# A change to a kernel

A Trainium2 kernel in raw Bass. Each change is traced through the code before it is run; then its result is given, and at the end why.

## The inputs

The reference program's inputs, by name, type and shape:

~~~text
x: float32 [6250, 256]
src: int32 [100000]
dst: int32 [100000]
edge_weight: float32 [100000]
L0_gnn_W: float32 [256, 256]
L0_ffn_gate_w: float32 [256, 16]
L0_ffn_gate_b: float32 [16]
L0_ffn_w1: float32 [16, 256, 512]
L0_ffn_b1: float32 [16, 512]
L0_ffn_w2: float32 [16, 512, 256]
L0_ffn_b2: float32 [16, 256]
L0_ffn_gamma: float32 [256]
L0_ffn_beta: float32 [256]
~~~

## The kernel

This version passes the check below. Parts that the changes do not touch are left out, as marked.

~~~python
import math
import concourse.bass as bass
from concourse import mybir
from contextlib import ExitStack
class Chain:
    def __init__(self, engine, done):
        self.engine, self.done, self.base, self.n, self.per, self.turn = engine, done, 0, 0, 0, 0
    def enter(self, turn, per):
        if not self.per:
            self.base += self.n
        self.turn, self.per, self.n = turn, per, 0
    def leave(self, turns):
        assert self.n == self.per, (self.n, self.per)
        self.base, self.per, self.turn, self.n = self.base + turns * self.per, 0, 0, 0
    def __call__(self, instruction):
        instruction.then_inc(self.done, 1)
        self.n += 1
        self.engine.wait_ge(self.done, self.turn * self.per + (self.base + self.n))
def await_turn(engine, sem, turn, per, value):
    if isinstance(turn, int):
        if per * turn + value > 0:
            engine.wait_ge(sem, per * turn + value)
    else:
        engine.wait_ge(sem, turn * per + value)
def gnn_moe_kernel(nc, x, src, dst, edge_weight, gnn_w, gate_w, gate_b, w1, b1, w2, b2, gamma, beta, out):
    fp32, bf16, i32, u32, i16 = mybir.dt.float32, mybir.dt.bfloat16, mybir.dt.int32, mybir.dt.uint32, mybir.dt.int16
    ALU, ACT, AX = mybir.AluOpType, mybir.ActivationFunctionType, mybir.AxisListType
    ds = bass.ds
    P = 128
    N, D = x.shape
    NE = src.shape[0]
    EX, _, F = w1.shape
    EPS = 1e-5
    NB = D // P
    NW = -(-N // P)
    WB = 7
    WT = NW // WB
    assert WB * WT == NW
    NP = NW * P
    LASTW = N - (NW - 1) * P
    SH = P.bit_length() - 1
    CT = 56
    NC = 14
# ... lines 44 to 50 stand in the diff
    QC = P * KG
    assert 2 * P * SP_ >= P * CT + NW * (RG - 1)
    PIECES = 3
    PARTS = [(0, 4), (4, 14)]
    TB = 14
# ... lines 56 to 62 stand in the diff
    JUNK = GROWS
    FB = F // P
    MAXT = 2 * NP // P + EX
    NWT = MAXT // 2 + 1
    xn2_dram = nc.dram_tensor("xn2_rows", [NP, D], fp32).ap()
    y_dram = nc.dram_tensor("expert_out", [2 * NP + 5 * P, D], fp32).ap()
    xn_dram = nc.dram_tensor("xn_rows", [NP, D], fp32).ap()
    recs_dram = nc.dram_tensor("edge_groups", [GROWS + NC * QC, 2 * RG], fp32).ap()
    ctx = ExitStack()
    with ctx:
        def sb(name, shape, dt):
            return ctx.enter_context(nc.sbuf_tensor(name, shape, dt))
        def bank(name, shape, dt=fp32):
            return ctx.enter_context(nc.psum_tensor(name, shape, dt))
        def sem(name):
            return ctx.enter_context(nc.semaphore(name))
        ones = sb("ones", [P, P], fp32)
        ident = sb("ident", [P, P], fp32)
        iota_i = sb("iota_i", [P, P], i32)
        iota_two = sb("iota_two", [P, 2 * P], fp32)
        iota_f, iota_next = (iota_two[:, h * P:(h + 1) * P] for h in range(2))
        part_i = sb("part_i", [P, 1], i32)
        part_f = sb("part_f", [P, 1], fp32)
        eps = sb("eps", [P, 1], fp32)
        upper = sb("upper", [P, P], bf16)
        ones_b = sb("ones_b", [P, P], bf16)
        nil = sb("nil", [P, D], bf16)
        x1 = sb("x1", [P, NWT, D], fp32)
        rstd2 = sb("rstd2", [P, NWT], fp32)
        shift2 = sb("shift2", [P, NWT], fp32)
        first_w = sb("first_w", [P, NW], fp32)
        second_w = sb("second_w", [P, NW], fp32)
        assert NW * EX <= 4 * D
        raw = x1[:, NW:NW + 4, :].rearrange("p w d -> p (w d)")[:, 0:NW * EX].rearrange("p (w e) -> p w e", e=EX)
        sums2, minus_mean2, squares2 = first_w, shift2[:, 0:NW], rstd2[:, 0:NW]
        gate_sb = sb("gate_sb", [P, NB, EX], fp32)
        gate_bb = sb("gate_bb", [P, EX], fp32)
        b1_cols = sb("b1_cols", [P, EX * FB], fp32)
        gathering = ctx.enter_context(ExitStack())
        def sb(name, shape, dt):
            return gathering.enter_context(nc.sbuf_tensor(name, shape, dt))
        wT = sb("wT", [P, NB, D + EX], fp32)
        tables = sb("tables", [P, 3, TT + GR], fp32)
        dst_i, row_f, wgt_f = tables[:, 0, :].bitcast(i32), tables[:, 1, :], tables[:, 2, :]
        quad_i = sb("quad_i", [1, NW + 1], i32)
        rings_i = sb("rings_i", [1, 1], i32)
        prepare = ctx.enter_context(ExitStack())
        def sb(name, shape, dt):
            return prepare.enter_context(nc.sbuf_tensor(name, shape, dt))
        b1_rows = sb("b1_rows", [EX * FB, P], fp32)
        w_rows = sb("w_rows", [P, NB, D], fp32)
        gate_c = sb("gate_c", [P, NB, EX], fp32)
        src_i = sb("src_i", [P, COLS], i32)
        dst_e = sb("dst_e", [P, COLS], i32)
        wgt_e = sb("wgt_e", [P, COLS], fp32)
        win_i = sb("win_i", [P, COLS], i32)
        low_i = sb("low_i", [P, COLS], i32)
        code = src_i
        row_b, place_b = (low_i[:].bitcast(bf16)[:, h * COLS:(h + 1) * COLS].rearrange("p (c t) -> p c t", t=CT) for h in range(2))
        VALUES = 2 * PIECES
        HB = TB // 2
        assert 3 * (TT + GR) * 4 >= VALUES * COLS * 2
        pieces = tables[:].rearrange("p q e -> p (q e)")[:, 0:VALUES * COLS // 2].bitcast(bf16).rearrange("p (e v b) -> p e v b", v=VALUES, b=2)
        win_b = sb("win_b", [P, CT, NC], bf16)
        iota_w = sb("iota_w", [P, NW, NC], bf16)
        upper_f = sb("upper_f", [P, P], fp32)
        work = sb("work", [P, CT * NW * NC // 2], fp32)
        hot = [work[:, CT * NW * c0 // 2:CT * NW * c1 // 2].bitcast(bf16).rearrange("p (t w c) -> p t w c", t=CT, w=NW) for c0, c1 in PARTS]
        CB = 2
        assert CT % CB == 0
        cum = [sb(f"cum{a}", [P, 2 * CB, NW, c1 - c0], i16) for a, (c0, c1) in enumerate(PARTS)]
        groups = sb("groups", [P, NC, NW], fp32)
        gend = sb("gend", [P, NC, NW], fp32)
        gstart = sb("gstart", [P, NC, NW + 1], fp32)
        cmask = sb("cmask", [P, NC, NW], fp32)
        wmask = sb("wmask", [P, NW, NC], fp32)
        gw = sb("gw", [P, NW, NC], fp32)
        iota_wi = gw[:].bitcast(i32)
        padded = iota_wi.rearrange("p w c -> p (w c)")
        xT = [gw[:].rearrange("p w c -> p (w c)")[:, q * D:(q + 1) * D].rearrange("p (b n) -> p b n", b=NB) for q in range(2)]
        gsum = sb("gsum", [P, NW], fp32)
        wsum = sb("wsum", [P, NW], fp32)
        wend = sb("wend", [P, NW], fp32)
        wstart = sb("wstart", [P, NW], fp32)
        wend_i = sb("wend_i", [1, NW], i32)
        last_i = sb("last_i", [1, NW], i32)
        q_i = sb("q_i", [P, KG], i32)
        q_f = sb("q_f", [P, KG], fp32)
        dest_f = sb("dest_f", [P, KG, NC], fp32)
        dest_i = sb("dest_i", [P, KG, NC], i32)
        slot_i, row_n = (there[:].rearrange("p (t c) -> p t c", t=CT) for there in (win_i, src_i))
        RP, RJ, RM = 3, 2, 3
        place_at = 0
        def again(*shape):
            nonlocal place_at
            size = math.prod(shape)
            place_at += size
            assert place_at <= work.shape[1]
            names = "abcd"[:len(shape)]
            return work[:, place_at - size:place_at].rearrange(f"p ({' '.join(names)}) -> p {' '.join(names)}", **dict(zip(names, shape)))
        rowhot = [again(HB, 2 * P).rearrange("p h r -> p (h r)").bitcast(bf16).rearrange("p (h r b) -> p h r b", h=HB, b=2) for q in range(RP)]
        colhot = [again(HB, SP_).rearrange("p h s -> p (h s)").bitcast(bf16).rearrange("p (h s b) -> p h s b", h=HB, b=2) for q in range(RJ)]
        fields_at = place_at
        fields = [again(HB * VALUES, SP_).rearrange("p h s -> p (h s)").bitcast(bf16).rearrange("p (h v s b) -> p h v s b", h=HB, v=VALUES, b=2) for q in range(RM)]
        by_field = work[:, fields_at:fields_at + TBLK * 2 * P].rearrange("p (b f e) -> p b f e", b=TBLK, f=2)
# ... lines 168 to 176 stand in the diff
        code_i = again(1, TT).bitcast(i32).rearrange("p a t -> p (a t)")
        sums = sb("sums", [P, NW], fp32)
        minus_mean = sb("minus_mean", [P, NW], fp32)
        squares = sb("squares", [P, NW], fp32)
        spent = sb("spent", [P, D], bf16)
        std = sb("std", [P, NW], fp32)
        rstd = sb("rstd", [P, NW], fp32)
        shift = sb("shift", [P, NW], fp32)
        xn = [sb("xn", [P, WB, D], fp32), x1[:, NW:NW + WB, :]]
        zeros = x1[:, NW + WB:NWT, :]
        ZW = GROWS // P * 2 * RG // 4
        assert ZW <= (NWT - NW - WB) * D
        bk = [bank(f"bank{i}", [P, 512]) for i in range(8)]
        sums_at = [[bk[4 + q], bk[2 + q]] for q in range(2)]
        consts = sem("consts")
        pads_set = sem("pads_set")
        src_in = sem("src_in")
        dst_in = sem("dst_in")
        wgt_in = sem("wgt_in")
        w_in = sem("w_in")
        b1_in = sem("b1_in")
        gate_in = sem("gate_in")
        x_in = [sem(f"x_in{t}") for t in range(WT)]
        pool_own = sem("pool_own")
        dve_own = sem("dve_own")
        dve_steps = sem("dve_steps")
        act_steps = sem("act_steps")
        pe_steps = sem("pe_steps")
        pool_steps = sem("pool_steps")
        sp_steps = sem("sp_steps")
        placed = sem("placed")
        rows_set = sem("rows_set")
        code_ready = sem("code_ready")
        left_ready = sem("left_ready")
        pieces_set = sem("pieces_set")
        w_t = sem("w_t")
        b1_turned = sem("b1_turned")
        wT_ready = sem("wT_ready")
        b1_taken = sem("b1_taken")
        gate_summed = sem("gate_summed")
        gate_c_ready = sem("gate_c_ready")
        wg_done = sem("wg_done")
        wg_ready = sem("wg_ready")
        x_turned = sem("x_turned")
        xT_ready = sem("xT_ready")
        x_gated = sem("x_gated")
        raw_kept = sem("raw_kept")
        hot_ready = [sem(f"hot_ready{a}") for a in range(2)]
        totals_ready = [sem(f"totals{a}") for a in range(2)]
        cum_added = sem("cum_added")
        numbered = sem("numbered")
        rowhot_ready = sem("rowhot_ready")
        colhot_ready = sem("colhot_ready")
        fields_ready = sem("fields_ready")
        permuted = sem("permuted")
        recs_ready = sem("recs_ready")
        dest_ready = sem("dest_ready")
        zero_set = sem("zero_set")
        zeroed = sem("zeroed")
        recs_sent = sem("recs_sent")
        rec_rows_in = sem("rec_rows_in")
        fields_parted = sem("fields_parted")
        recs_turned = sem("recs_turned")
        tables_ready = sem("tables_ready")
        act_own = sem("act_own")
        std_ready = sem("std_ready")
        shift_ready = sem("shift_ready")
        xn_ready = sem("xn_ready")
        xn_stored = [sem(f"xn_stored{q}") for q in range(2)]
        BATCHES = NC * NBATCH
        LAG = BATCHES - NW
        assert LAG > 0
        def by_two(columns):
            return columns[:].rearrange("p (e b) -> p e b", b=2)
        with nc.Block() as block:
            @block.sync
            def _(sp):
                def edges(to, given, there):
                    sp.dma_start(to[0:112, :], given[0:112 * COLS].rearrange("(p e) -> p e", e=COLS)).then_inc(there, 16)
                    sp.dma_start(to[112:P - 1, :], given[112 * COLS:(P - 1) * COLS].rearrange("(p e) -> p e", e=COLS)).then_inc(there, 16)
# ... lines 257 to 282 left out
                g8 = P // RG
# ... lines 284 to 326 left out
            def _(act):
# ... lines 328 to 387 left out
                for b in range(TBLK):
                    m = min(P, TT - b * P)
                    act.activation(by_field[0:m, b, :, :].rearrange("p f (g s) -> p f g s", s=RG),
                                   rec_rows[0:m, b, :, :, :].rearrange("p g f s -> p f g s"), ACT.Copy).then_inc(fields_parted, 1)
            @block.vector
            def _(dve):
# ... lines 394 to 407 left out
                def starts(a):
# ... lines 409 to 413 left out
                    link(v.tensor_scalar(pad, totals, float(RG - 1), None, ALU.add))
                    link(v.tensor_scalar(pad, pad, RG.bit_length() - 1, None, ALU.arith_shift_right))
# ... lines 416 to 420 left out
                    link(v.scalar_tensor_tensor(cum[a][:, 2 * CB - 1, :, :], gstart[:, c0:c1, 0:NW].rearrange("p c w -> p w c"), float(RG),
# ... lines 422 to 453 left out
                def destinations():
# ... lines 455 to 475 left out
                    tile_shift = (P // RG).bit_length() - 1
# ... lines 477 to 479 left out
                    link(v.tensor_scalar(rings_i[:], last_i[:, NW - 1:NW], float(GR), None, ALU.add))
                    v.tensor_scalar(rings_i[:], rings_i[:], GR.bit_length() - 1, None, ALU.arith_shift_right)
# ... lines 482 to 557 left out
                v.memset(row_f[:, TT:TT + GR], 0.0)
                v.memset(wgt_f[:, TT:TT + GR], 0.0)
                v.memset(dst_i[:, TT:TT + GR], 0)
# ... lines 561 to 630 left out
                        for h in range(2):
                            s = nc.tensor.matmul(sums_at[c % 2][h][:, 0:2 * PIECES * SP_], rowhot[n % RP][:, k // 2, h * P:(h + 1) * P, k % 2],
                                                 fields[n % RM][:, k // 2, :, :, k % 2].rearrange("p v s -> p (v s)"),
                                                 start=b == 0 and k == 0, stop=b == NBATCH - 1 and k == TB - 1)
                    s.then_inc(permuted, 1)
                    if n >= LAG:
                        turn_x(n - LAG)
                    if n > LAG:
                        gate_x(n - LAG - 1)
                gate_x(NW - 1)
                for b in range(TBLK):
                    m = min(P, TT - b * P)
                    pe.wait_ge(fields_parted, b + 1)
                    if b >= 4:
                        pe.wait_ge(tables_ready, b - 3)
                    for f in range(2):
                        s = nc.tensor.transpose(bk[b % 4][:, f * P:f * P + m], by_field[0:m, b, f, :], ident[0:m, 0:m])
                    s.then_inc(recs_turned, 1)
        prepare.close()
        def sb(name, shape, dt):
            return gathering.enter_context(nc.sbuf_tensor(name, shape, dt))
        PR = GR // 2
        hbuf = sb("hbuf", [P, 1 + PR, 2, D], fp32)
        ix = sb("ix", [P, GR], i32)
        marks = sb("marks", [P, 2, GR], fp32)
        picks = sb("picks", [P, 2, 2, 2 * P], fp32)
        agg = [sb(f"agg{q}", [P, D], fp32) for q in range(2)]
        aggT = [sb(f"aggT{q}", [P, NB, P], fp32) for q in range(2)]
        gathered = [sem(f"gathered{j}") for j in range(PR)]
        ix_set = sem("ix_set")
        marks_set = sem("marks_set")
        pick_ready = sem("pick_ready")
        pair_in = sem("pair_in")
        used = sem("used")
        closed = sem("closed")
        agg_ready = sem("agg_ready")
        agg_turned = sem("agg_turned")
        aggT_ready = sem("aggT_ready")
        projected = sem("projected")
        x1_added = sem("x1_added")
        spent2 = sb("spent2", [P, D], bf16)
        mean2_set = sem("mean2_set")
        squared2 = sem("squared2")
        HALF = GR // 2
        def window_pairs(engine, window):
            for w in range(4):
                window(w, w % 2)
            with engine.Fori(2, NW // 2) as i:
                window(i * 2, 0)
                window(i * 2 + 1, 1)
            window(NW - 1, 0)
        def ring_turns(engine, body):
            rings = engine.value_load(rings_i[0:1, 0:1], min_val=2, max_val=TT // GR)
            body(0)
            with engine.Fori(1, rings) as i:
                body(i)
        with nc.Block() as block:
            @block.sync
            def _(sp):
                def body(i):
                    for j in range(PR):
                        sp.wait_ge(pick_ready, i * PR + (j + 1))
                        if j == 0:
                            sp.sem_inc(sp_steps, 1)
                        sp.wait_ge(gathered[j], i * 32 + 32)
                        sp.sem_inc(pair_in, 1)
                ring_turns(sp, body)
            @block.gpsimd
            def _(pool):
                def body(i):
                    for j in range(PR):
                        if j % (PR // 2) == 0:
                            pool.wait_ge(ix_set, i * 2 + (j // (PR // 2) + 1))
                        await_turn(pool, used, i, PR, j + 1 - PR)
                        pool.sem_inc(pool_steps, 1)
                        for k in range(2):
                            pool.indirect_dma_start(hbuf[:, 1 + j, k, :], None, xn_dram,
                                                    bass.IndirectOffsetOnAxis(ap=ix[:, 2 * j + k:2 * j + k + 1], axis=0)).then_inc(gathered[j], 16)
                ring_turns(pool, body)
            @block.vector
            def _(dve):
                v = nc.vector
                def number(i, h):
                    v.tensor_copy(ix[:, h * HALF:(h + 1) * HALF], dst_i[:, ds(i * GR + h * HALF, HALF)]).then_inc(ix_set, 1)
                def body(i):
                    if isinstance(i, int):
                        number(0, 0)
                        number(0, 1)
                    else:
                        dve.wait_ge(pick_ready, i * PR)
                        dve.sem_inc(dve_steps, 1)
                    v.tensor_copy(marks[:], tables[:, 1:3, ds(i * GR, GR)]).then_inc(marks_set, 1)
                    dve.wait_ge(marks_set, i + 1)
                    dve.sem_inc(dve_steps, 1)
                    for j in range(PR):
                        await_turn(dve, used, i, PR, j - 1)
                        await_turn(dve, pick_ready, i, PR, j - 1)
                        dve.sem_inc(dve_steps, 1)
                        for k in range(2):
                            s = v.tensor_scalar(picks[:, j % 2, k, :], iota_two[:], marks[:, 0, 2 * j + k:2 * j + k + 1],
                                                marks[:, 1, 2 * j + k:2 * j + k + 1], ALU.is_equal, ALU.mult)
                        s.then_inc(pick_ready, 1)
                        if j == 2 and not isinstance(i, int):
                            number(i, 1)
                        if j == PR // 2 + 2:
                            number(i + 1, 0)
                ring_turns(dve, body)
            @block.tensor
            def _(pe):
                def quad(s, q):
                    place = s & (PR - 1)
                    for j in range(2):
                        pe.wait_ge(pair_in, s + j)
                        for k in range(2):
                            m = nc.tensor.matmul(bk[q][:, 0:D], picks[:, j, k, q * P:(q + 1) * P],
                                                 hbuf[:, ds(place + j, 1), k, :].rearrange("p s d -> p (s d)"),
                                                 start=False, stop=False, skip_group_check=True)
                        yield m
                def turn(w, q):
                    pe.wait_ge(agg_ready, w + 1)
                    await_turn(pe, aggT_ready, w, 1, -1)
                    for b in range(NB):
                        s = nc.tensor.transpose(bk[2 + q][:, b * P:(b + 1) * P], agg[q][:, b * P:(b + 1) * P], ident[:])
                    s.then_inc(agg_turned, 1)
                def project(w, q):
                    pe.wait_ge(aggT_ready, w + 1)
                    await_turn(pe, x1_added, w, 1, -1)
                    for b in range(NB):
                        nc.tensor.matmul(bk[4 + q][:, 0:D + EX], aggT[q][:, b, :], wT[:, b, :], start=b == 0, stop=False, skip_group_check=True)
                    nc.tensor.matmul(bk[4 + q][:, D:D + EX], ident[:], raw[:, ds(w, 1), :].rearrange("p w e -> p (w e)"), start=False, stop=False, skip_group_check=True)
                    s = nc.tensor.matmul(bk[4 + q][:, 0:D], ident[:], x1[:, ds(w, 1), :].rearrange("p w d -> p (w d)"), start=False, stop=True, skip_group_check=True)
                    s.then_inc(projected, 1)
                def window(w, q):
                    first = pe.value_load(quad_i[0:1, ds(w, 1)], min_val=1, max_val=TT // 2)
                    end = pe.value_load(quad_i[0:1, ds(w + 1, 1)], min_val=3, max_val=TT // 2)
                    await_turn(pe, agg_ready, w, 1, -1)
                    nc.tensor.matmul(bk[q][:, 0:D], nil[:, 0:P], nil[:], start=True, stop=False, skip_group_check=True)
                    with pe.Fori(first, end, 2) as s:
                        for m in quad(s, q):
                            m.then_inc(used, 1)
                    for m in quad(end, q):
                        pass
                    m.then_inc(closed, 1)
                    if not isinstance(w, int) or w >= 1:
                        turn(w - 1, 1 - q)
                    if not isinstance(w, int) or w >= 2:
                        project(w - 2, q)
                window_pairs(pe, window)
                pe.wait_ge(closed, NW)
                pe.sem_inc(used, PR)
                turn(NW - 1, 0)
                project(NW - 2, 1)
                project(NW - 1, 0)
            @block.scalar
            def _(act):
                def turned(w, q):
                    act.wait_ge(agg_turned, w + 1)
                    await_turn(act, projected, w, 1, -1)
                    act.activation(aggT[q][:], bk[2 + q][:, 0:D].rearrange("p (b n) -> p b n", b=NB), ACT.Copy).then_inc(aggT_ready, 1)
                def added(w, q):
                    here = x1[:, ds(w, 1), :].rearrange("p w d -> p (w d)")
                    act.wait_ge(projected, w + 1)
                    act.activation(here, bk[4 + q][:, 0:D], ACT.Copy, accum_out=sums2[:, ds(w, 1)])
                    act.activation(raw[:, ds(w, 1), :].rearrange("p w e -> p (w e)"), bk[4 + q][:, D:D + EX], ACT.Copy).then_inc(x1_added, 1)
                    act.wait_ge(x1_added, w + 1)
                    act.activation(minus_mean2[:, ds(w, 1)], sums2[:, ds(w, 1)], ACT.Copy, scale=-1.0 / D).then_inc(mean2_set, 1)
                    act.wait_ge(mean2_set, w + 1)
                    act.activation(spent2[:], here, ACT.Square, bias=minus_mean2[:, ds(w, 1)], accum_out=squares2[:, ds(w, 1)]).then_inc(squared2, 1)
                def window(w, q):
                    act.wait_ge(closed, w + 1)
                    await_turn(act, agg_turned, w, 1, -1)
                    act.sem_inc(act_steps, 1)
                    act.activation(agg[q][:], bk[q][:, 0:D], ACT.Copy).then_inc(agg_ready, 1)
                    if not isinstance(w, int) or w >= 1:
                        turned(w - 1, 1 - q)
                    if not isinstance(w, int) or w >= 2:
# ... lines 807 to 1361 left out
~~~

## The check

Each version is built for the chip and then run in the instruction-level simulator with its race detector on. The run must end, and the outputs must be finite and agree with the reference within bounds. A version can fail by a data race, a semaphore race, a deadlock, NaN or inf, wrong values, a read of memory that it has not written, or a refusal by the build. The simulator fills memory that was never written with NaN and refuses most reads of bytes that still belong to an earlier tile.

## Change 1, to the kernel above

~~~diff
--- before.py
+++ after.py
@@ -44,7 +44,7 @@
     COLS = CT * NC
     assert P * COLS >= NE > (P - 1) * COLS
     RESTE = NE - (P - 1) * COLS
-    RG = 16
+    RG = 8
     SP_ = 32
     KR = SP_ // RG
     KG = 2 * KR
@@ -56,7 +56,7 @@
     TWO = 2 * P
     LEAST = 4 * P // RG
     NBATCH = CT // TB
-    GR = 32
+    GR = 16
     TT = -(-(-(-NE // P) + 4 * NW + 1) // GR) * GR
     TBLK = -(-TT // P)
     GROWS = TT * (P // RG)
@@ -168,9 +168,10 @@
         recs_at = place_at
         passed = again(KG, NC, NW + 1)
         delta = again(NC, NW + 1)
-        place_at = recs_at
+        deltas_end, place_at = place_at, recs_at
         recs = again(NC * KG, 2 * RG).rearrange("p (c k) (f s) -> p c k f s", c=NC, f=2)
         rec_rows = again(TBLK, P // RG, 2 * RG).rearrange("p b g (f s) -> p b g f s", f=2)
+        place_at = max(place_at, deltas_end)
         step = again(NC, NW + 1)
         gpos = again(NW, NC)
         iota_rows = again(1, 2 * P).rearrange("p o r -> p (o r)").bitcast(bf16).rearrange("p (r b) -> p r b", b=2)
~~~

### Trace

1. The diff, hunk by hunk.
 - `RG` 16 to 8: edge-group size. `KR`, `KG`, `QC`, `LEAST`, `GROWS`, `ZW`, the shapes of `passed`, `recs`, `rec_rows`, `q_i`, `q_f`, `dest_f`, `dest_i`, and `recs_dram` follow.
 - `GR` 32 to 16: ring length. `TT`, the pad of `tables`, `PR`, `HALF`, `ix`, `marks`, `hbuf`, `gathered[j]`, `rings_i` follow.
 - `deltas_end` and `place_at = max(...)`: where `step`, `gpos`, `iota_rows`, `code_i` start in `work`.

2. Sizes. `COLS` = 56*14 = 784, so ceil(NE/P) lies in 778..784. `LAG > 0` gives NW < 56, NW is an odd multiple of 7, and `ZW` must fit after `x1[:, NW + WB:]`; take NW = 49, D = 256. `TT`: 975..981 rounds up to 992 for either `GR`. `TBLK` = 8. `KR` = 4, `KG` = 8, `QC` = 1024; 1024*8 = 8192 = 2*P*SP_, so the groups tile a chunk exactly. The assertion needs 8192 >= 7168 + 343, true. `GROWS` = 15872, `ZW` = 124*16//4 = 496, as before.

3. Does `work` overflow? It has 56*49*14/2 = 19208 words. rowhot 3*1792, colhot 2*224, fields 3*1344 sum to 9856. `passed` = 8*14*50 = 5600, `delta` = 700: 6300. `recs` 1792 + `rec_rows` 2048 = 3840. Without the max, `step` would start inside `passed`; with it, at 16156. Then 700 + 686 + 256 + 992 reaches 18790. The assertion in `again` holds.

4. Does the alias of `passed` over `recs` and `rec_rows` become new trouble? Formerly `passed` (2800) covered all of `recs` and part of `rec_rows`, with `delta` on part of the rest. The same pair of uses, destinations first and records afterwards, needed ordering then too; the new extent adds no other tenant below 6300. The waits themselves are in lines left out.

5. SBUF in the first block, in bytes, with EX = 16 and `NWT` = 58: constants about 3600, `x1` 59392, the rest of the outer tensors about 1300, `wT` 2176, `tables` 12096, `b1_rows`/`w_rows`/`gate_c` 2688, five edge tables 15680, `win_b`/`iota_w`/`upper_f` 3452, `work` 76832, `cum` 5488, six window tables 16520, small rows 1380, `q_*` and `dest_*` 960, statistics 1176, `spent` 512, `xn` 7168. About 210420 against about 208 KiB (the Trainium skill's SBUF page: 224 KiB less 16 KiB scratch). Growth is 480 less 192 from `tables`, so 288. It fits on this estimate, with little to spare.

6. `pieces` needs 9408 bytes; `tables` holds 3*1008*4 = 12096. The pads at `TT:TT + GR` are 16 wide. The last `number(i + 1, 0)` at i = 61 reads 992..999, inside the memset pad.

7. Does the record layout scale? `starts` adds `RG - 1` = 7, shifts by 3, and multiplies by `float(RG)`. `tile_shift` is log2(16) = 4. `rec_rows` is 16 groups of 8, and `"p f (g s)"` with s=RG gives 128 again. Transposes into banks use unchanged widths. Scatter counts are left out.

8. Ring, PR = 8. `quad_i` starts at 1 and steps by 2, so s is odd; `place = s & 7` is 1,3,5,7 and `hbuf` slots reach 8 of 0..8. Pair 1 of turn 1 (s = 9) lands in slot 1, matching Pool's `1 + j`. Pool waits `used` >= 8*i + j - 7: turn 1, j = 0 waits 1, so pair 1 was consumed.

9. Is `ix` overwritten while gathers read it? In turn i, `number(i, 1)` follows the wait at j = 2 for `used` >= 8i + 1, behind every gather of turn i-1. `number(i + 1, 0)` at j = 6 follows `used` >= 8i + 5, beyond pairs 1..4 of the first half. Both j values are inside `range(8)`. Closed.

10. Can it deadlock? Pool at j = 4 needs `ix_set` 2i + 2, issued at DVE's j = 2, which needs only pair 8i + 1 used. A boundary quad needs pairs s and s+1; their picks need `used` s - 1, already reached. Middle turns such as i = 30 differ only in the offset 240. At the end `used` is end - 1, plus `sem_inc(used, PR)` = end + 7. With `rings_i` = (last + 16) >> 4, rings*8 <= last/2 + 8, and the final DVE wait is rings*8 - 2, within end + 7 if last is near 2*end. The definition of `last_i` is left out, but both terms scale with `GR`.

11. `gathered[j]` gains 32 per turn, and the next turn's increments follow `used`, which follows `pair_in` and the wait. No wait can be met by a foreign turn. `marks` waits `pick_ready` 8i, the last reader of the former turn.

12. Weighing: no printed line fails. The riskiest access is `step` beside the enlarged `passed` and `delta`, closed by `place_at = max(place_at, deltas_end)`. Remaining risks are the tight SBUF total and unseen literals tied to the old group size. The forecast is a pass.

Verdict before the run: it passes the check (chance of passing: 77 in 100).

### Result

The version failed with a data race.

~~~text
RaceCondition: Single-core race (core 0)
WRITE(ix) without proper synchronization with prior op READ(ix) that updates gathered2 to 1616, but this WRITE only waited on gathered2 >= 1600.
Prior Instruction I-4703 :  PL DMACopy out=[dt.float32@hbuf_set+1536:[[4608, 128], [1, 256]]] in=[dt.float32@xn_rows_set:[[256, 6272], [1, 256]], dt.int32@ix_set+4:[[16, 128], [1, 1]], R[Pool_last_index_4701]] queue=qPoolDynamic mode=Copy oob_is_err=True cce_op=AluOpType.bypass single_packet=False ant_dge_precooked=False  update:S[gathered2]+=16
Current Instruction I-4889 : DVE TensorCopy out=[dt.int32@ix_set:[[16, 128], [1, 8]]] in=[dt.int32@tables_set:R[DVE_tmp_4894][[3024, 128], [1, 8]]]  update:S[ix_set]++1
~~~

## Trying a fix

The `DVE` write is `number(i + 1, 0)`: columns 0 to 7 of `ix`. The unfinished reader gathers through `ix` column 4, `j` = 2, `k` = 0. Since `gathered2` gains 32 a turn, 1616 belongs to turn 50 and 1600 only closes turn 49. Step 9 takes `used` >= 8i + 5, here 405, as proof that the gathers of the first half ended. But `pe.sem_inc(used, PR)` adds 8 after the last window without any pair having arrived. The numbers fit `end` = 401: pairs 401 and 402 are read, `used` jumps from 400 to 408, and pairs 403 and 404 may be in flight. `RG = 8` likely moved the end of the data there; `number(i, 1)` stays behind real uses. The repair must make the overwrite wait for arrival. `pair_in` counts exactly that, in order.

~~~diff
--- before.py
+++ after.py
@@ -735,4 +735,5 @@
                             number(i, 1)
                         if j == PR // 2 + 2:
+                            dve.wait_ge(pair_in, i * PR + PR // 2)
                             number(i + 1, 0)
                 ring_turns(dve, body)
~~~

`pair_in` >= 8i + 4 follows SP's waits on `gathered[0]` to `gathered[3]` for turn i, so every reader of the half is done. Only SP raises it, in order. No cycle arises: SP needs picks up to 8i + 4, issued already, and Pool needs `used` 8i - 4 at most. At `end` = 401 the 51 turns ask for `used` 406, within 408. A fault in left-out lines, or in later code that this race hid, remains possible. Chance of passing: 86 in 100.

The patched version passed the check.

The run confirms that ordering the copy behind `pair_in` removes the race in the simulator; the patched version was not run on a chip. It cures the fault. Before the bump `used` already implies this wait, so only tail overlap is given up. "`number(i, 1)` stays behind real uses" is false at `end` = 401: matmuls raise `used` only to 400, so the wait for 401 in turn 50 is met by the bump. That copy is still safe. It needs the pairs up to 8i = 400, and PE had waited for pair 402 before the bump. Likewise "without any pair having arrived" holds only for the pairs past end + 1.

## Why change 1 failed

A count raised without a landing proves no landing beyond those that follow from what the engine raising it had already waited for or drained. The rule comes from the message and the code: a unit of `used` that a matmul signals carries the arrival of its pair, while the lump carries only the arrivals up to end + 1 that PE had already waited for.

The passing kernel has the same copy and bump; there the last boundary likely fell where end + 1 covered the half (not run). On a chip the accesses are equally unordered, but such pairs lie past end + 1 and PE never reads them. Output is likely unharmed if the stray indices are in range.

The trace in hindsight. For `number(i + 1, 0)`, step 9 assumed that every unit of `used` comes from a matmul that had waited on `pair_in`. Step 10 itself wrote "plus `sem_inc(used, PR)` = end + 7" but used it only to rule out deadlock. Put beside `pe.wait_ge(pair_in, s + j)`, whose last value is end + 1, it shows up to six pairs released without proof.

Step 9's claim for `number(i, 1)` at j = 2 holds in any run that ends. There DVE's last wait gives rings*8 - 2 <= end + 7, so 8i <= end + 1 in every turn, and the pairs up to 8i had landed even where the bump meets the wait.

Step 12's "no printed line fails" is false for the copy in `number(i + 1, 0)`. It named the `work` alias as the riskiest access and never came back to the ring's end. Step 2 is wrong that all of 975..981 rounds up to 992 for either `GR`: with `GR` = 16, 975 and 976 round to 976. The row step of 3024 in the message is 3*(992 + 16), so `TT` is 992 in this run, and the sizes in steps 3 and 6 that use it hold.

To carry over. When a ring's length changes, redo the last turn: where a progress semaphore gets a lump increment to release the tail, check each buffer rewrite behind it against what had really landed (`pair_in`), not against the count.
